# A change to a kernel

A Trainium2 kernel in raw Bass. Each change is traced through the code before it is run; then its result is given, and at the end why.

## The inputs

From the reference program:

~~~python
kernel_name = 'mk_xattn_ffn_d2_seqx_r4_3b4068'
~~~

The reference program's inputs, by name, type and shape:

~~~text
x: float32 [4, 512, 512]
ctx_1024: float32 [4, 512, 256]
fside_BxSx2_0: float32 [4, 512, 2]
L0_xattn_in_proj_w: float32 [512, 256]
L0_xattn_conv_w: float32 [512, 4]
L0_xattn_conv_b: float32 [512]
L0_xattn_x_proj_w: float32 [48, 512]
L0_xattn_dt_proj_w: float32 [512, 16]
L0_xattn_dt_proj_b: float32 [512]
L0_xattn_A_log: float32 [512, 16]
L0_xattn_D: float32 [512]
L0_ffn_weight: float32 [512, 512]
L0_ffn_scale: float32 [512]
L0_ffn_expert_masks: float32 [32, 512, 512]
L0_ffn_router_w: float32 [32, 512]
L1_xattn_Wq: float32 [512, 512]
L1_xattn_Wkv: float32 [256, 1024]
L1_xattn_Wout: float32 [512, 512]
L1_xattn_bout: float32 [512]
L1_ffn_gate_up_packed: int32 [2816, 64]
L1_ffn_gate_up_scales: float16 [4, 2816]
L1_ffn_down_packed: int32 [512, 176]
L1_ffn_down_scales: float16 [11, 512]
~~~

## The kernel

This version passes the check below. Parts that the changes do not touch are left out, as marked.

~~~python
import math
from contextlib import ExitStack
from dataclasses import dataclass
import concourse.bass as bass
from concourse import mybir
F32 = mybir.dt.float32
F16 = mybir.dt.float16
I32 = mybir.dt.int32
U32 = mybir.dt.uint32
ALU = mybir.AluOpType
ACT = mybir.ActivationFunctionType
AX = mybir.AxisListType
P = 128
B, S, D = 4, 512, 512
NT = S // P
TILES = B * NT
DT = D // P
# ... lines 18 to 20 left out
        self.eng, self.sem, self.n = eng, sem, 0
# ... lines 22 to 25 left out
    def wait(self, n=None):
        self.eng.wait_ge(self.sem, self.n if n is None else n)
    def link(self, ins):
        self.mark(ins)
        self.wait()
class Space:
    def __init__(self, nc, ctx, tag):
        self.nc, self.ctx, self.tag, self.sems = nc, ctx, tag, []
    def sb(self, name, shape, dt=F32):
        return self.ctx.enter_context(self.nc.sbuf_tensor(f"{self.tag}_{name}", shape, dt))
    def ps(self, name, shape, dt=F32):
        return self.ctx.enter_context(self.nc.psum_tensor(f"{self.tag}_{name}", shape, dt))
    def sem(self, name):
        s = self.ctx.enter_context(self.nc.semaphore(f"{self.tag}_{name}"))
        self.sems.append(s)
        return s
    def clear(self):
        nc = self.nc
        engines = (nc.sync, nc.tensor, nc.scalar, nc.vector, nc.gpsimd)
# ... lines 45 to 54 left out
def stage_ssm(nc, X, ident, scratch, ins):
    DC, CK = 4, 2
    DR, DS = 16, 16
    PAD = DC - 1
    W = 2
    HALVES = DT // W
    PER = HALVES * DS
# ... lines 62 to 70 stand in the diff
        ctxP = sb("ctxP", [P, B, CK, S + PAD])
        w_tap = sb("w_tap", [P, DC, CK, D])
        w_xp = sb("w_xp", [P, DT, DR + 2 * DS])
        w_dt = sb("w_dt", [DR, D])
        par = sb("par", [P, DT, DC + 3])
        negA = sb("negA", [P, DT, DS])
        skip = sb("skip", [P, DT, P])
        acc = sb("acc", [P, DT, S])
        u = sb("u", [P, 2, DT, S])
        du = sb("du", [P, 2, DT, S])
        delta = sb("delta", [P, 2, DT, S])
# ... lines 82 to 92 left out
        psI = ps("psI", [P, 2, S])
# ... lines 94 to 98 left out
        ctx_in = [sem(f"ctx_in{i}") for i in range(B)]
# ... lines 100 to 104 left out
        abs_done, relu_done, e_done, l_done, delta_done, du_done, z_done = (sem(n) for n in (
# ... lines 106 to 112 left out
        def steps(b, hh):
            return b * HALVES + hh + 1
# ... lines 115 to 131 left out
        with nc.Block() as block:
# ... lines 133 to 151 left out
            def _(pe):
                def convolve(nb, m):
                    e, i = divmod(m, DC * CK)
                    k, c = divmod(i, CK)
                    if i == 0:
# ... lines 157 to 163 stand in the diff
                        mm.then_inc(inproj, 1)
                def project_states(nb):
                    for e in range(DT):
                        pe.wait_ge(u_done, DT * nb + (e + 1 if nb == 0 and e >= 2 else max(e + 1, 2) if nb == 0 else DT))
                        mm = nc.tensor.matmul(psI[0:DR + 2 * DS, 0, :], w_xp[:, e, :], u[:, nb % 2, e, :], start=(e == 0), stop=(e == DT - 1))
                    mm.then_inc(xdbl_ps, 1)
# ... lines 170 to 176 stand in the diff
                        pe.wait_ge(y_done, W * half + w + 1)
                        for t in range(NT):
                            mm = nc.tensor.transpose(psY[:, w, t * P:(t + 1) * P], yo[:, w, t * P:(t + 1) * P], ident[:])
                        mm.then_inc(turned, 1)
                pe.wait_ge(ctx_in[0], 16)
# ... lines 182 to 191 left out
                for g, b, hh, n in passes():
                    j = hh * DS + n
                    half = b * HALVES + hh
                    if n == 0:
                        if half >= 1:
                            turn(half - 1)
                        for w in range(W):
                            if half >= 1:
# ... lines 200 to 217 stand in the diff
                        elif whole(g):
                            pe.wait_ge(hC_both, wholes(g + 1))
# ... lines 220 to 224 left out
            def _(act):
# ... lines 226 to 233 left out
                def gate_z(nb, t):
                    act.wait_ge(ln_done, 1)
                    nc.scalar.activation(zs[:, nb % 2, t, :], X4[:, nb, t, :], ACT.Silu, scale=rstd[:, nb * NT + t, :],
                                         bias=shift[:, nb * NT + t, :]).then_inc(z_done, 1)
                def keep_states(nb):
                    act.wait_ge(xdbl_ps, nb + 1)
                    if nb >= 1:
                        act.wait_ge(bc_out, 16 * nb)
                    nc.scalar.activation(xdbl[:], psI[0:DR + 2 * DS, 0, :], ACT.Copy).then_inc(xdbl_sb, 1)
                def send_states(nb):
                    act.wait_ge(xdbl_sb, nb + 1)
                    act.dma_start(scratch[nb], xdbl[DR:, :]).then_inc(bc_out, 16)
# ... lines 246 to 252 stand in the diff
                    nc.scalar.activation(part, part, ACT.Exp, scale=-1.0).then_inc(e_done, 1)
                    act.wait_ge(e_done, steps(nb, hh))
                    nc.scalar.activation(part, part, ACT.Ln, bias=1.0).then_inc(l_done, 1)
                act.dma_start(w_in, ins["in_proj_wT"].rearrange("(c p) e -> p c e", p=P)).then_inc(w_loaded, 16)
                act.dma_start(par[:], ins["channels"].rearrange("(c p) k -> p c k", p=P)).then_inc(par_in, 16)
# ... lines 258 to 271 left out
                for g, b, hh, n in passes():
# ... lines 273 to 275 left out
                    for w in range(W):
# ... lines 277 to 283 left out
                        nc.scalar.activation(dA[:, q % RA, :], delta[:, b % 2, e, :], ACT.Exp, scale=negA[:, e, n:n + 1]).then_inc(dA_done, 1)
                    if j == 1:
                        for e in range(W, DT):
                            split_step(b, e)
# ... lines 288 to 301 stand in the diff
                            keep_states(b + 1)
                            send_states(b + 1)
# ... lines 304 to 309 left out
            def _(pool):
# ... lines 311 to 320 left out
                def project(g):
                    pool.wait_ge(h_done, W * (g + 1))
                    if g >= RC:
                        pool.wait_ge(summed, W * (g - RC + 1))
                    nc.gpsimd.tensor_tensor(hC[:, 1, g % RC, :], dBu[:, g % RB, 1, :], BC[:, g % RING, 1, :], ALU.mult).then_inc(hC_done[1], 1)
# ... lines 326 to 332 left out
                for g in range(TOTAL):
                    if g + LEAD < TOTAL:
                        weigh_states(*order[g + LEAD])
                    if not whole(g):
                        project(g)
            @block.vector
            def _(dve):
                chain = Tally(dve, own)
# ... lines 341 to 348 stand in the diff
                    part = slice(hh * W, (hh + 1) * W)
                    nc.vector.tensor_tensor(du[:, nb % 2, part, :], delta[:, nb % 2, part, :], u[:, nb % 2, part, :], ALU.mult).then_inc(du_done, 1)
# ... lines 351 to 363 left out
                def project(g, w):
                    dve.wait_ge(h_done, W * g + w + 1)
                    if g >= RC:
                        dve.wait_ge(summed, W * (g - RC) + w + 1)
                    nc.vector.tensor_tensor(hC[:, w, g % RC, :], dA[:, (W * g + w) % RA, :], BC[:, g % RING, 1, :],
                                            ALU.mult).then_inc(hC_both if w else hC_done[0], 1)
                def gate_y(half):
                    b, hh = divmod(half, HALVES)
# ... lines 372 to 377 left out
                def add_results(half):
                    b, hh = divmod(half, HALVES)
# ... lines 380 to 400 left out
                for g, b, hh, n in passes():
# ... lines 402 to 405 left out
                    for w in range(W):
# ... lines 407 to 409 left out
                        nc.vector.tensor_tensor_scan(h, dA[:, q % RA, :], dBu[:, g % RB, w, :], 0.0, ALU.mult, ALU.add).then_inc(h_done, 1)
                    project(g, 0)
                    if whole(g):
                        project(g, 1)
                    if half >= 1 and n == 0:
# ... lines 415 to 427 stand in the diff
                            add_delta(b + 1, 0)
                        if j == 28:
                            weigh_u(b + 1, 0)
                gate_y(B * HALVES - 1)
                add_results(B * HALVES - 1)
# ... lines 433 to 435 left out
def make_identity(nc, tiles, sems):
# ... lines 437 to 445 left out
def stage_experts(nc, X, ident, ident16, gate, scratch, row_sems, shared, ahead, ins):
# ... lines 447 to 449 left out
    NW, SLOTS, XR = 21, 4, 4
    EARLY, SECOND = 6, 10
    SPARE = NW - TILES
    LAST = TILES - NT
    rows, results = scratch
    fetched, returned, mask_in = row_sems
    NS = len(mask_in)
    with ExitStack() as ctx:
        sp_ = Space(nc, ctx, "moe")
        sb, ps, sem = sp_.sb, sp_.ps, sp_.sem
        XP = sb("XP", [P, TILES, D])
        XST = sb("XST", [P, TILES, 2 * DT, P], F16)
        W = sb("W", [P, NW, DT * D], F16)
# ... lines 463 to 465 left out
        ctx0, Wkv, keys_in = ahead
# ... lines 467 to 495 left out
        psO = ps("psO", [P, SLOTS, D])
# ... lines 497 to 499 left out
        psT = psO[:, 0:2]
# ... lines 501 to 520 left out
        before = spare[:, 5632:5632 + TILES * E].rearrange("p (t e) -> p t e", e=E)
        psI = psO[:, 2, 0:TILES]
# ... lines 523 to 525 left out
        loaded, tern_in, consts, mv_done, rooted, xn_done, hi_done, lo_done = (sem(n) for n in (
# ... lines 527 to 529 left out
        cum, ranked, pos_done, tables, parts, evac, zeroed = (sem(n) for n in (
            "cum", "ranked", "pos_done", "tables", "parts", "evac", "zeroed"))
# ... lines 532 to 539 left out
        with nc.Block() as block:
# ... lines 541 to 784 left out
            def _(pe):
# ... lines 786 to 792 left out
                def score(b):
# ... lines 794 to 853 left out
def stage_attention(nc, X, ident, ident16, gate, results, ahead, late, ins):
    H, HD = 32, 16
    CK = 2
    AXES, HALF = 2, HD // 4
    FQ = AXES * HALF
    HW = 4 * HD
    NPAIR = H // 2
    HV = HD + 1
    G, NG = 4, H // 4
    SCALE = HD ** -0.5
    PI = math.pi
    NP_ = 4
# ... lines 866 to 868 left out
    with ExitStack() as ctx:
        a_ = Space(nc, ctx, "att")
        sb = a_.sb
        Wq = sb("Wq", [P, DT, D])
        ctx0, Wkv, keys_in = ahead
        freq = sb("freq", [P, FQ])
        ctxT = (ctx0, sb("ctx1", [P, CK, S]))
# ... lines 876 to 879 left out
        parts16 = sb("parts16", [P, 2, H, HW], F16)
        t_sin = sb("t_sin", [P, D])
        nm = sb("nm", [P, 3, NT, P], F16)
        pick = sb("pick", [P, 2, P], F16)
        stats = sb("stats", [P, TILES, 6])
        Pr = sb("Pr", [P, NP_, 2, S])
# ... lines 886 to 888 left out
        returned_to = (Pr[:, 2:4].rearrange("p i w s -> p (i w) s"), room[:, 0:NT * D].rearrange("p (t d) -> p t d", d=D),
                       room[:, NT * D:2 * NT * D].rearrange("p (t d) -> p t d", d=D),
                       words[:, 0:NT * D].bitcast(F32).rearrange("p (t d) -> p t d", d=D))
        back_in = [ctx.enter_context(nc.semaphore(f"att_back_in{k}")) for k in range(B)]
        wq_in, wout_in = (ctx.enter_context(nc.semaphore(f"att_{k}_in")) for k in ("wq", "wout"))
# ... lines 894 to 900 stand in the diff
        mx = sb("mx", [P, 3, NT, G])
        nmT = sb("nmT", [P, 3, S], F16)
        OT = sb("OT", [P, S])
        rec = sb("rec", [P, NT, G])
        ring = a_.ps("ring", [P, 3, S])
# ... lines 906 to 913 stand in the diff
        table4 = table[:].rearrange("p s w (b t) f -> p s w b t f", t=NT)
        KEYS = 1
# ... lines 916 to 922 stand in the diff
        PIECES = (("turn", 0), ("turn", 1), ("out", 0), ("out", 1), ("turn", 2), ("out", 2), ("out", 3), ("turn", 3),
                  ("out", 4), ("out", 5), ("out", 6), ("out", 7))
        def half(j):
            return slice(HW * (j % 2), HW * (j % 2) + HW)
        def row_order(j):
            return slice(2 * (j % 2) + j // 2, 2 * (j % 2) + j // 2 + 1)
        def slot_of(kt, n):
            return 2 * (kt // 2) + n % 2, 2 * (kt % 2) + n // 2
        def piece_at(s, n, ob):
            slot = (s + LEAD) * 2 + n // 2
            if ob is None or n % 2 == 0 or slot % 4 == 3 or slot // 4 * 3 + slot % 4 >= len(PIECES):
                return None
            return PIECES[slot // 4 * 3 + slot % 4]
        def steps():
            for s in range(-LEAD, STEPS + NT):
                yield s, divmod(s, NT), divmod(s + LEAD, NT)
# ... lines 939 to 952 left out
        for b in range(B):
# ... lines 954 to 956 left out
            order.extend(items)
        place = {item: r for r, item in enumerate(order)}
        marks = []
        def batch(b, ob, run):
# ... lines 961 to 968 stand in the diff
            h_turned, xo_done, o_proj, biased, added = (None if first else p_.sem(n) for n in ("h_turned", "xo_done", "o_proj", "biased", "added"))
            readded, rstd_done = (p_.sem(n) if first else None for n in ("readded", "rstd_done"))
            ORDER = KEYS_FIRST if first else MIXED
            dst = (QT, KT)
            if first:
                pos = OT[:, 2 * TILES * FQ:2 * TILES * FQ + TILES * AXES].rearrange("p (t a) -> p t a", a=AXES)
                ang, turns, turns_f = (x.rearrange("p (w t f) -> p w t f", w=2, t=TILES) for x in (
                    t_sin[:, 0:2 * TILES * FQ], t_sin[:, 2 * TILES * FQ:].bitcast(I32), OT[:, 0:2 * TILES * FQ]))
            pos_in, numbered, consts, mv_done, rooted, ang_done, sin_done = (p_.sem(n) if first else None for n in (
# ... lines 978 to 988 stand in the diff
                              v_proj=v_proj, rstd_done=rstd_done, consts=consts))
            def claim(pe, item):
                r = place[(b, *item)]
                if r >= 3:
                    of, kind, n = order[r - 3]
                    if kind == "proj":
                        pe.wait_ge(marks[of]["lo_done"], n + 1)
                    elif kind == "score":
                        pe.wait_ge(marks[of]["maxed"], n + 1)
# ... lines 998 to 1006 left out
            def project(pe, k):
                s, t = ORDER[k]
                rows = slice(t * P, (t + 1) * P)
                out = claim(pe, ("proj", k))
                if k == 0:
                    pe.wait_ge(ctx_in[b], 16)
                if first and k == 0:
                    pe.wait_ge(wkv_in, 16)
                if first and k == ORDER.index((0, 0)):
                    pe.wait_ge(wq_in, 16)
                if s == KEYS:
                    for c in range(CK):
                        mm = nc.tensor.matmul(out, ctxT[b % 2][:, c, rows], Wkv[:, c, 0:D], start=(c == 0), stop=(c == CK - 1))
                else:
                    pe.wait_ge(xT_done, t + 1)
                    for c in range(DT):
                        mm = nc.tensor.matmul(out, xT[:, c, rows], Wq[:, c, :], start=(c == 0), stop=(c == DT - 1))
                mm.then_inc(proj, 1)
            def on_sync(sp):
                def fetch_back(k):
                    sp.dma_start(returned_to[k], resT[:, k * NT:(k + 1) * NT, :]).then_inc(back_in[k], 16)
                if first:
# ... lines 1029 to 1035 left out
                    sp.dma_start(ctxT[1][:], ins["ctxT"][1].rearrange("(c p) s -> p c s", p=P)).then_inc(ctx_in[1], 16)
                if 1 <= b < B - 1:
                    sp.wait_ge(prev["proj"], LAST)
                    sp.wait_ge(prev["v_proj"], NT)
                    sp.dma_start(ctxT[(b + 1) % 2][:], ins["ctxT"][b + 1].rearrange("(c p) s -> p c s", p=P)).then_inc(ctx_in[b + 1], 16)
                if first:
                    sp.wait_ge(readded, TILES)
                else:
                    sp.wait_ge(late.gu_done, b)
                for k in range(PER):
# ... lines 1046 to 1055 stand in the diff
                    if t >= 2:
                        pe.wait_ge(xT_done, t - 1)
# ... lines 1058 to 1073 stand in the diff
                        if n == 0:
                            pe.wait_ge(prev["o_done"], NG)
                        for c in range(DT):
                            mm = nc.tensor.transpose(out[:, c * P:(c + 1) * P], heads[:, n, c * P:(c + 1) * P], ident[:])
                        mm.then_inc(h_turned, 1)
                    else:
                        t, w = divmod(n, 2)
                        if b == 1 and n == 0:
                            pe.wait_ge(wout_in, 32)
# ... lines 1083 to 1086 left out
                        mm.then_inc(o_proj, 1)
                def score(g, kt, n):
# ... lines 1089 to 1100 stand in the diff
                    mm.then_inc(nm_turned, 1)
                def key_scores(g, kt, pair):
                    i = (g * NT + kt) * 2 + pair
                    if kt == 0 and pair == 0:
                        pe.wait_ge(nmT_done, g + 1)
                    if first and i == 0:
# ... lines 1107 to 1113 stand in the diff
                        rows = half(w)
                        nc.tensor.matmul(psT[:, i % 2, w, :], KT[rows, g * G // 2 + pair, kt * P:(kt + 1) * P], QT[rows, g * G // 2 + pair, :], start=True, stop=False)
                    for w in (1 - pair, pair):
                        rows = half(w)
                        mm = nc.tensor.matmul(psT[:, i % 2, w, :], pick[rows, pair, :], nmT[rows, g % 3, :], start=False, stop=True)
# ... lines 1119 to 1128 left out
                def turn_results(g):
                    pe.wait_ge(ot_done, g + 1)
                    out = claim(pe, ("results", g))
                    for qt in range(NT):
                        mm = nc.tensor.transpose(out[:, qt * P:(qt + 1) * P], OT[:, qt * P:(qt + 1) * P], ident[:])
                    mm.then_inc(o_turned, 1)
                def project_first():
                    project(pe, 0)
                    project_values(0)
# ... lines 1138 to 1182 stand in the diff
                        score(m, mk, 0)
                    if here:
                        key_scores(g, kt, 0)
# ... lines 1186 to 1207 left out
            def on_scalar(act):
                def keep_turned(t):
                    act.wait_ge(turned, t + 1)
                    nc.scalar.activation(xT[:, :, t * P:(t + 1) * P], psX[:, t % 2, :].rearrange("p (c k) -> p c k", c=DT),
# ... lines 1212 to 1228 stand in the diff
                def send_maxima(g):
                    act.wait_ge(nm_turned, g + 1)
                    nc.scalar.activation(nmT[:, g % 3, :], bank(("maxima", g))[:, 0:S // 2].bitcast(F16), ACT.Copy).then_inc(nmT_done, 1)
                def keep_results(g):
                    act.wait_ge(av_done, NT * (g + 1))
                    if g >= 1:
                        act.wait_ge(o_turned, g)
                    elif b:
                        act.wait_ge(prev["o_turned"], NG)
                    nc.scalar.activation(OT[:], psO[:], ACT.Copy).then_inc(ot_done, 1)
                def keep_first():
                    act.wait_ge(ang_done, 1)
                    nc.scalar.activation(table[:, 1], ang, ACT.Sin).then_inc(sin_done, 1)
                    act.wait_ge(consts, 2)
                    keep_values(0)
                    high_parts(0)
                    keep_values(1)
# ... lines 1246 to 1284 stand in the diff
                    keep_next()
                for s, (g, kt), (m, mk) in steps():
                    for pair in range(2):
                        i = (g * NT + kt) * 2 + pair
                        if 0 <= g < NG:
                            act.wait_ge(st_done, i + 1)
                            if i >= NP_:
                                act.wait_ge(av_done, (i - NP_) // 2 + 1)
                            nc.scalar.activation(Pr[:, i % NP_], psT[:, i % 2], ACT.Exp).then_inc(exp_done, 1)
# ... lines 1294 to 1305 left out
            def on_vector(dve, chain):
# ... lines 1307 to 1311 left out
                def rotate(k):
# ... lines 1313 to 1317 left out
                    if k >= 1:
                        dve.wait_ge(rot_done, k)
                    elif b:
                        dve.wait_ge(prev["rot_done"], LAST)
                    chain.mark(nc.vector.tensor_tensor(t_sin[:].rearrange("p (h a w) -> p h a w", h=H, w=2), whole, sin, ALU.mult))
                    chain.link(nc.vector.tensor_tensor(whole, whole, cos, ALU.mult))
                    c2, s2 = (x.rearrange("p (a w) -> p a w", w=2) for x in (q, t_sin[:]))
                    chain.link(nc.vector.tensor_tensor(c2[:, :, 0], c2[:, :, 0], s2[:, :, 1], ALU.subtract))
# ... lines 1326 to 1332 stand in the diff
                    dve.wait_ge(biased, t + 1)
                    dve.wait_ge(o_proj, n + 1)
                    nc.vector.tensor_tensor(X4[:, ob, t, cols], X4[:, ob, t, cols], bank(("out", n))[:, 0:WIDE], ALU.add).then_inc(added, 1)
                def normalise(g):
# ... lines 1337 to 1340 left out
                    elif b:
                        dve.wait_ge(prev["o_done"], NG)
                    chain.link(nc.vector.reciprocal(rec[:], o[:, :, :, HD]))
                    if ob is not None and g == 0:
# ... lines 1345 to 1362 stand in the diff
                            chain.mark(nc.vector.bn_stats(stats[:, t, :], X[:, t, :]))
                    if g == NG - 1:
# ... lines 1365 to 1368 left out
                        nc.vector.tensor_scalar(mv[:, NT:, 1:2], mv[:, NT:, 1:2], LN_EPS, None, ALU.add).then_inc(mv_done, 1)
# ... lines 1370 to 1440 left out
                if first:
                    rotate_first()
# ... lines 1443 to 1461 stand in the diff
                        decode(g - NG + 2)
                    if first and kt == NT - 1:
                        row_stats(g)
            def on_gpsimd(pool):
                if first:
                    nc.gpsimd.iota(shift[:, 0:1], [[0, 1]], base=0, channel_multiplier=4).then_inc(numbered, 1)
                    nc.gpsimd.memset(V[:], 0.0).then_inc(consts, 1)
                    pool.wait_ge(consts, 1)
                    nc.gpsimd.memset(V[:, :, 0:H * HV].rearrange("p t (h e) -> p t h e", h=H)[:, :, :, HD:HV], 1.0).then_inc(consts, 1)
# ... lines 1471 to 1473 left out
                    pool.wait_ge(consts, 4)
                    for w in range(2):
                        for pair in range(2):
                            row = w * HW + 32 * pair
                            nc.gpsimd.memset(pick[row:row + 2, pair, :], 1.0).then_inc(consts, 1)
                if b == 1:
                    pool.wait_ge(prev["consts"], 8)
                if b:
                    pool.wait_ge(wout_in, 32)
# ... lines 1483 to 1488 stand in the diff
        with nc.Block() as block:
            @block.sync
# ... lines 1491 to 1524 left out
def late_tiles(nc, ctx):
    GU = 2 * 11 * P
    sb = Space(nc, ctx, "late").sb
    return Late(sb("Vgu", [P, DT, GU], F16), sb("words", [P, GU], I32), sb("sign", [P, GU // 2], I32), sb("shift", [P, 3], I32),
                sb("heads", [P, NT, D]), sb("xo", [P, DT, S]), sb("Wout", [P, DT, D]), sb("bout", [P, D]),
                ctx.enter_context(nc.semaphore("late_vals")), ctx.enter_context(nc.semaphore("late_gu_done")),
                [ctx.enter_context(nc.semaphore(f"late_chunk_in{i}")) for i in range(DT)])
# ... lines 1532 to 1535 left out
def stage_mlp(nc, X, ident, stored, late, ins, out):
# ... lines 1537 to 1544 left out
    with ExitStack() as ctx:
        m_ = Space(nc, ctx, "mlp")
        sb, sem = m_.sb, m_.sem
# ... lines 1548 to 1557 left out
        first = sb("first", [P, 2, S])
# ... lines 1559 to 1574 left out
        consts, own = sem("consts"), sem("own")
        h_turned, xo_done, o_proj, biased, o_added = (sem(n) for n in ("h_turned", "xo_done", "o_proj", "biased", "o_added"))
# ... lines 1577 to 1891 left out
def program(nc, ins, out):
    with ExitStack() as ctx:
        X = ctx.enter_context(nc.sbuf_tensor("X", [P, TILES, D], F32))
        ident = ctx.enter_context(nc.sbuf_tensor("ident", [P, P], F32))
        ident16 = ctx.enter_context(nc.sbuf_tensor("ident16", [P, P], F16))
# ... lines 1897 to 1903 left out
        rows = nc.dram_tensor("rows", (B * S, D), F32).ap()
        results = nc.dram_tensor("results", (B * S, D), F32).ap()
        make_identity(nc, (ident, ident16), id_done)
        stage_ssm(nc, X, ident, bc_rows, ins)
        XS = ctx.enter_context(nc.sbuf_tensor("XS", [P, 4, D], F32))
        tern = ctx.enter_context(nc.sbuf_tensor("tern", [P, DT * D], F16))
        keys_in = [ctx.enter_context(nc.semaphore(f"keys_in{i}")) for i in range(2)]
        Wkv = XS[:].rearrange("p (c h) d -> p c (h d)", c=2)
# ... lines 1912 to 1926 left out
~~~

## The check

Each version is built for the chip and then run in the instruction-level simulator with its race detector on. The run must end, and the outputs must be finite and agree with the reference within bounds. A version can fail by a data race, a semaphore race, a deadlock, NaN or inf, wrong values, a read of memory that it has not written, or a refusal by the build. The simulator fills memory that was never written with NaN and refuses most reads of bytes that still belong to an earlier tile.

## Change 1, to the kernel above

~~~diff
--- before.py
+++ after.py
@@ -62,9 +62,9 @@
     TOTAL = B * PER
     RING, RB, RA, RC = 5, 4, 4, 4
     LEAD = 2
-    FULL, FULL_LAST = 8, 4
+    FULL, FULL_LAST = 4, 4
     LAST = TOTAL - PER
-    STEP = 5
+    BEGIN, STEP = 4, 4
     with ExitStack() as ctx:
         sp_ = Space(nc, ctx, "ssm")
         sb, ps, sem = sp_.sb, sp_.ps, sp_.sem
@@ -157,7 +157,7 @@
                         if e >= 2:
                             pe.wait_ge(u_done, DT * nb + e - 1)
                         elif nb >= 1:
-                            pe.wait_ge(relu_done, DT * nb)
+                            pe.wait_ge(delta_done, HALVES * nb)
                     mm = nc.tensor.matmul(psI[:, e % 2, :], w_tap[:, k, c, e * P:(e + 1) * P], ctxP[:, nb, c, k:k + S],
                                           start=(i == 0), stop=(i == DC * CK - 1))
                     if i == DC * CK - 1:
@@ -170,7 +170,7 @@
                 def project_steps(nb, e):
                     pe.wait_ge(xdbl_sb, nb + 1)
                     if e >= 2:
-                        pe.wait_ge(relu_done, DT * nb + e - 1)
+                        pe.wait_ge(delta_done, steps(nb, 0))
                     nc.tensor.matmul(psI[:, e % 2, :], w_dt[:, e * P:(e + 1) * P], xdbl[0:DR, :], start=True, stop=True).then_inc(dtp, 1)
                 def turn(half):
                     for w in range(W):
@@ -200,18 +200,18 @@
                                 pe.wait_ge(added, W * (half - 1) + w + 1)
                             nc.tensor.matmul(psY[:, w, :], skip[:, hh * W + w, :], u[:, b % 2, hh * W + w, :], start=True, stop=False)
                     if b + 1 < B:
-                        if j == 0:
+                        if j == BEGIN:
                             pe.wait_ge(ctx_in[b + 1], 16)
                             pe.wait_ge(tap_done, DC)
                             pe.wait_ge(padded, 1)
                         for m in range(DT * DC * CK):
-                            if j == m // (DC * CK) * STEP + m % (DC * CK) * STEP // (DC * CK):
+                            if j == BEGIN + m // (DC * CK) * STEP + m % (DC * CK) * STEP // (DC * CK):
                                 convolve(b + 1, m)
                         if j == 21:
                             project_states(b + 1)
-                        if j == 23 or j == 25:
-                            project_steps(b + 1, j - 23)
-                            project_steps(b + 1, j - 22)
+                        if j == 23 or j == 28:
+                            for e in range(0 if j == 23 else W, W if j == 23 else DT):
+                                project_steps(b + 1, e)
                     for w in range(W):
                         if w == 0:
                             pe.wait_ge(hC_done[0], g + 1)
@@ -246,7 +246,8 @@
                 def split_step(nb, e):
                     act.wait_ge(dtp, DT * nb + e + 1)
                     nc.scalar.activation(acc[:, e, :], psI[:, e % 2, :], ACT.Abs, bias=par[:, e, DC + 1:DC + 2]).then_inc(abs_done, 1)
-                    nc.scalar.activation(delta[:, nb % 2, e, :], psI[:, e % 2, :], ACT.Relu, bias=par[:, e, DC + 1:DC + 2]).then_inc(relu_done, 1)
+                    act.wait_ge(abs_done, DT * nb + e + 1)
+                    nc.scalar.activation(psI[:, e % 2, :], psI[:, e % 2, :], ACT.Relu, bias=par[:, e, DC + 1:DC + 2]).then_inc(relu_done, 1)
                 def soften(nb, hh):
                     part = acc[:, hh * W:(hh + 1) * W, :]
                     act.wait_ge(abs_done, DT * nb + (hh + 1) * W)
@@ -288,14 +289,14 @@
                     if b == 0 and j == 3:
                         act.wait_ge(mv_done, 1)
                         nc.scalar.activation(rstd[:], mv[:, :, 1:2], ACT.Sqrt).then_inc(rooted, 1)
-                    if j == 5:
+                    if j == 3:
                         soften(b, 1)
                     if b == 0 and j == 10:
                         for t in range(NT):
                             gate_z(0, t)
                     if b + 1 < B:
-                        if j in (8, 13, 18, 22):
-                            e = (8, 13, 18, 22).index(j)
+                        if j in (11, 15, 19, 22):
+                            e = (11, 15, 19, 22).index(j)
                             gate_u(b + 1, e)
                             gate_z(b + 1, e)
                         if j == 24:
@@ -341,8 +342,8 @@
                 def add_delta(nb, hh):
                     dve.wait_ge(l_done, steps(nb, hh))
                     dve.wait_ge(relu_done, DT * nb + (hh + 1) * W)
-                    part = delta[:, nb % 2, hh * W:(hh + 1) * W, :]
-                    nc.vector.tensor_tensor(part, part, acc[:, hh * W:(hh + 1) * W, :], ALU.add).then_inc(delta_done, 1)
+                    part = slice(hh * W, (hh + 1) * W)
+                    nc.vector.tensor_tensor(delta[:, nb % 2, part, :], psI[:], acc[:, part, :], ALU.add).then_inc(delta_done, 1)
                 def weigh_u(nb, hh):
                     dve.wait_ge(delta_done, steps(nb, hh))
                     dve.wait_ge(u_done, DT * (nb + 1))
@@ -415,13 +416,13 @@
                         gate_y(half - 1)
                     if half >= 1 and n == 1:
                         add_results(half - 1)
-                    if b == 0 and j == 4:
+                    if b == 0 and j == 5:
                         dve.wait_ge(rooted, 1)
                         chain.link(nc.vector.reciprocal(rstd[:], rstd[:]))
                         nc.vector.scalar_tensor_tensor(out=shift[:], in0=mv[:, :, 0:1], scalar=-1.0, in1=rstd[:], op0=ALU.mult, op1=ALU.mult).then_inc(ln_done, 1)
-                    if j == 8:
+                    if j == 4:
                         add_delta(b, 1)
-                    if j == 9:
+                    if j == 6:
                         weigh_u(b, 1)
                     if b + 1 < B:
                         if j == 27:
@@ -894,7 +895,8 @@
         wkv_in = keys_in[1]
         resT = results.rearrange("(t p) d -> p t d", p=P)
         ctx_in = [keys_in[0], *(ctx.enter_context(nc.semaphore(f"att_ctx_in{k}")) for k in range(1, B))]
-        a_.sems.extend([*ctx_in[1:], *back_in, wq_in, wout_in])
+        stacked = [ctx.enter_context(nc.semaphore(f"att_stacked{k}")) for k in range(4)]
+        a_.sems.extend([*ctx_in[1:], *back_in, wq_in, wout_in, *stacked])
         V = sb("V", [P, NT, H * HV + 32 - HV])
         QT = sb("QT", [P, NPAIR, S], F16)
         KT = sb("KT", [P, NPAIR, S], F16)
@@ -906,8 +908,10 @@
         psT = a_.ps("psT", [P, 2, 2, S])
         psO = a_.ps("psO", [P, S])
         psX = psT[:, 0]
-        psV = psT[:, 1, 0, :]
-        psP = [x.bitcast(F16).rearrange("p (h k) -> p h k", h=8) for x in (psT[:, 1, 1, :], psO[:])]
+        psV = psT[:, 1]
+        parts = [x.rearrange("p (h x) -> p h x", h=H) for x in (
+            *(parts16[:, i].rearrange("p h x -> p (h x)") for i in range(2)),
+            *(Pr[:, i].rearrange("p w s -> p (w s)").bitcast(F16) for i in range(2, 4)))]
         X4 = X[:].rearrange("p (b t) d -> p b t d", t=NT)
         mv4 = mv[:].rearrange("p (b t) k -> p b t k", t=NT)
         rstd4 = rstd[:].rearrange("p (b t) k -> p b t k", t=NT)
@@ -916,7 +920,6 @@
         MIXED = ((KEYS, 0), (KEYS, 1), (0, 0), (KEYS, 2), (0, 1), (KEYS, 3), (0, 2), (0, 3))
         KEYS_FIRST = tuple((s, t) for s in (KEYS, 0) for t in range(NT))
         LAST = len(MIXED)
-        FILLS = 2
         STEPS = NT * NG
         LEAD = 6
         WIDE = D // 2
@@ -961,8 +964,8 @@
             p_ = Space(nc, ctx, f"att_{run}")
             prev = marks[b - 1] if b else None
             xn_done, turned, xT_done = (p_.sem(n) for n in ("xn_done", "turned", "xT_done"))
-            proj, v_proj, v_done, rot_done, hi_done, lo_done, parts, evac = (
-                p_.sem(n) for n in ("proj", "v_proj", "v_done", "rot_done", "hi_done", "lo_done", "parts", "evac"))
+            proj, v_proj, v_done, rot_done, hi_done, lo_done, twin_done = (
+                p_.sem(n) for n in ("proj", "v_proj", "v_done", "rot_done", "hi_done", "lo_done", "twin_done"))
             scored, maxed, nm_done, nm_turned, nmT_done, st_done, exp_done, av_done, ot_done, o_turned, o_done = (
                 p_.sem(n) for n in ("scored", "maxed", "nm_done", "nm_turned", "nmT_done", "st_done", "exp_done", "av_done", "ot_done", "o_turned", "o_done"))
             first = run == "first"
@@ -978,11 +981,16 @@
                 "pos_in", "numbered", "consts", "mv_done", "rooted", "ang_done", "sin_done"))
             def bank(item):
                 return ring[:, place[(b, *item)] % 3, :]
-            def rows_of(k, low):
-                rows = parts16[:, k % 2].rearrange("p h (r w d) -> p h r w d", r=2, w=2)
-                return rows[:, :, :, low, :] if ORDER[k][0] == KEYS else rows[:, :, low, :, :]
-            def twice(x):
-                return x.rearrange("p (h d) -> p h d", h=H).unsqueeze(2).broadcast_to([P, H, 2, HD])
+            def high_rows(k):
+                rows = parts[k % 4].rearrange("p h (r w d) -> p h r w d", r=2, w=2)
+                return rows[:, :, :, 0, :] if ORDER[k][0] == KEYS else rows[:, :, 0, :, :]
+            def low_rows(k, twin):
+                rows = parts[k % 4].rearrange("p h (r w d) -> p h r w d", r=2, w=2)
+                return rows[:, :, twin, 1, :] if ORDER[k][0] == KEYS else rows[:, :, 1, twin, :]
+            def heads_of(x):
+                return x.rearrange("p (h d) -> p h d", h=H)
+            def await_stacked(eng, k):
+                eng.wait_ge(stacked[k % 4], 16 * (LAST // 4 * b + k // 4 + 1))
             a_.sems.extend(p_.sems)
             marks.append(dict(lo_done=lo_done, maxed=maxed, nmT_done=nmT_done, o_done=o_done, xo_done=xo_done, added=added, av_done=av_done,
                               rot_done=rot_done, nm_done=nm_done, nm_turned=nm_turned, o_turned=o_turned, xn_done=xn_done, proj=proj,
@@ -1046,10 +1054,10 @@
                     sp.dma_start(words[k:P:PER, :], ins["gate_upT"][b * P // PER:(b + 1) * P // PER, :]).then_inc(late.chunk_in[b], 16)
             def on_tensor(pe):
                 def project_values(t):
-                    if t >= 1:
-                        pe.wait_ge(v_done, t)
+                    if t >= 2:
+                        pe.wait_ge(v_done, t - 1)
                     for c in range(CK):
-                        mm = nc.tensor.matmul(psV, ctxT[b % 2][:, c, t * P:(t + 1) * P], Wkv[:, c, D:], start=(c == 0), stop=(c == CK - 1))
+                        mm = nc.tensor.matmul(psV[:, t % 2, :], ctxT[b % 2][:, c, t * P:(t + 1) * P], Wkv[:, c, D:], start=(c == 0), stop=(c == CK - 1))
                     mm.then_inc(v_proj, 1)
                 def turn_rows(t):
                     pe.wait_ge(xn_done, t + 1)
@@ -1058,16 +1066,6 @@
                     for c in range(DT):
                         mm = nc.tensor.transpose(psX[:, t % 2, c * P:(c + 1) * P], xn[:, t, c * P:(c + 1) * P], ident[:])
                     mm.then_inc(turned, 1)
-                def turn_parts(k):
-                    pe.wait_ge(lo_done, k + 1)
-                    for f in range(FILLS):
-                        i = FILLS * k + f
-                        if i >= 2:
-                            pe.wait_ge(evac, i - 1)
-                        for h in range(8):
-                            pair = 8 * f + h
-                            mm = nc.tensor.transpose(psP[f][:, h, :], parts16[:, k % 2, 2 * pair:2 * pair + 2, :], ident16[:])
-                        mm.then_inc(parts, 1)
                 def project_out(kind, n):
                     out = claim(pe, (kind, n))
                     if kind == "turn":
@@ -1089,12 +1087,15 @@
                     i = (g * NT + kt) * NT + n
                     j, qt = slot_of(kt, n)
                     rows, pair = half(j), (g * G + j) // 2
-                    q_step = max(ORDER.index((0, qt)), ORDER.index((KEYS, NT - 1)))
-                    pe.wait_ge(evac, FILLS * q_step + pair // 8 + 1)
+                    if i == 0:
+                        for t in range(NT):
+                            await_stacked(pe, ORDER.index((KEYS, t)))
+                    if g == 0 and kt % 2 == 0 and n < 2:
+                        await_stacked(pe, ORDER.index((0, qt)))
                     out = claim(pe, ("score", i))
                     nc.tensor.matmul(out, QT[rows, pair, qt * P:(qt + 1) * P], KT[rows, pair, :], start=True, stop=True).then_inc(scored, 1)
                 def turn_maxima(g):
-                    pe.wait_ge(nm_done, g + 1)
+                    pe.wait_ge(nm_done, 2 * (g + 1))
                     v = claim(pe, ("maxima", g))[:, 0:S // 2].bitcast(F16)
                     for qt in range(NT):
                         mm = nc.tensor.transpose(v[:, qt * P:(qt + 1) * P], nm[:, g % 3, qt, :], ident16[:])
@@ -1107,7 +1108,6 @@
                         pe.wait_ge(consts, 8)
                     if i == 1:
                         pe.wait_ge(v_done, NT)
-                        pe.wait_ge(evac, FILLS * LAST)
                     if i >= 2:
                         pe.wait_ge(exp_done, i - 1)
                     for w in (1 - pair, pair):
@@ -1138,45 +1138,36 @@
                     project(pe, 1)
                     project_values(1)
                     project(pe, 2)
-                    turn_parts(0)
                     project(pe, 3)
                     project_values(2)
                     turn_rows(0)
                     turn_rows(1)
-                    turn_parts(1)
                     project(pe, 4)
                     turn_rows(2)
                     turn_rows(3)
-                    turn_parts(2)
                     project(pe, 5)
                     project_values(3)
-                    for k in range(3, LAST - 1):
-                        turn_parts(k)
-                        if k + 3 < LAST:
-                            project(pe, k + 3)
+                    project(pe, 6)
+                    project(pe, 7)
                 def project_next():
                     project_values(0)
+                    project_values(1)
                     turn_rows(0)
                     project(pe, 1)
                     turn_rows(1)
                     project(pe, 2)
                     turn_rows(2)
                     turn_rows(3)
-                    for k in range(LAST - 1):
-                        turn_parts(k)
-                        if k + 3 < LAST:
-                            project(pe, k + 3)
-                        if k == LAST - 3:
-                            project_values(1)
-                            project_values(2)
-                    project_values(3)
+                    for k in range(3, LAST):
+                        project(pe, k)
+                        if k == 4 or k == 6:
+                            project_values(k // 2)
                 if first:
                     project_first()
                 else:
                     project_next()
                 score(0, 0, 0)
                 score(0, 0, 1)
-                turn_parts(LAST - 1)
                 for s, (g, kt), (m, mk) in steps():
                     ahead, here, early = m < NG, 0 <= g < NG, s == -LEAD
                     if ahead and not early:
@@ -1212,17 +1203,20 @@
                                          ACT.Copy).then_inc(xT_done, 1)
                 def keep_values(t):
                     act.wait_ge(v_proj, t + 1)
-                    nc.scalar.activation(V[:, t, 0:H * HV].rearrange("p (h e) -> p h e", h=H)[:, :, 0:HD], psV.rearrange("p (h d) -> p h d", h=H), ACT.Copy).then_inc(v_done, 1)
+                    nc.scalar.activation(V[:, t, 0:H * HV].rearrange("p (h e) -> p h e", h=H)[:, :, 0:HD], psV[:, t % 2, :].rearrange("p (h d) -> p h d", h=H), ACT.Copy).then_inc(v_done, 1)
                 def high_parts(k):
                     act.wait_ge(rot_done, k + 1)
-                    if k >= 2:
-                        act.wait_ge(parts, FILLS * (k - 1))
-                    nc.scalar.activation(rows_of(k, 0), twice(bank(("proj", k))), ACT.Copy).then_inc(hi_done, 1)
-                def keep_parts(k):
+                    if k >= 4:
+                        await_stacked(act, k - 4)
+                    elif k == 2 and first:
+                        act.wait_ge(readded, NT)
+                    elif k == 2:
+                        act.wait_ge(prev["av_done"], NT * NG)
+                    nc.scalar.activation(high_rows(k), heads_of(bank(("proj", k))).unsqueeze(2).broadcast_to([P, H, 2, HD]), ACT.Copy).then_inc(hi_done, 1)
+                def stack_parts(k):
                     s, t = ORDER[k]
-                    for f in range(FILLS):
-                        act.wait_ge(parts, FILLS * k + f + 1)
-                        nc.scalar.activation(dst[s][:, 8 * f:8 * f + 8, t * P:(t + 1) * P], psP[f], ACT.Copy).then_inc(evac, 1)
+                    act.wait_ge(twin_done, k + 1)
+                    act.dma_start_transpose(dst[s][:, :, t * P:(t + 1) * P], parts[k % 4].rearrange("p h x -> p (h x)")).then_inc(stacked[k % 4], 16)
                 def keep_heads(t):
                     act.wait_ge(h_turned, t + 1)
                     nc.scalar.activation(xo[:, :, t * P:(t + 1) * P], bank(("turn", t)).rearrange("p (c k) -> p c k", c=DT), ACT.Copy).then_inc(xo_done, 1)
@@ -1246,39 +1240,37 @@
                     act.wait_ge(mv_done, 1)
                     nc.scalar.activation(rstd[:, 0:NT], mv[:, 0:NT, 1:2], ACT.Sqrt).then_inc(rooted, 1)
                     high_parts(1)
-                    keep_parts(0)
+                    stack_parts(0)
                     keep_values(2)
                     keep_turned(0)
                     keep_turned(1)
                     high_parts(2)
-                    keep_parts(1)
+                    stack_parts(1)
                     high_parts(3)
                     keep_turned(2)
                     keep_turned(3)
-                    keep_parts(2)
+                    stack_parts(2)
                     high_parts(4)
                     keep_values(3)
                     for k in range(3, LAST):
-                        keep_parts(k)
+                        stack_parts(k)
                         if k + 2 < LAST:
                             high_parts(k + 2)
                 def keep_next():
                     keep_values(0)
                     high_parts(0)
+                    keep_values(1)
                     keep_turned(0)
                     keep_turned(1)
                     keep_turned(2)
                     keep_turned(3)
                     high_parts(1)
                     for k in range(LAST):
-                        keep_parts(k)
+                        stack_parts(k)
                         if k + 2 < LAST:
                             high_parts(k + 2)
-                        if k == LAST - 3:
-                            keep_values(1)
-                            keep_values(2)
-                        if k == LAST - 2:
-                            keep_values(3)
+                        if k == 3 or k == 5:
+                            keep_values(k // 2 + 1)
                 if first:
                     keep_first()
                 else:
@@ -1326,7 +1318,8 @@
                     nc.vector.tensor_tensor(c2[:, :, 1], s2[:, :, 0], c2[:, :, 1], ALU.add).then_inc(rot_done, 1)
                 def low_parts(k):
                     dve.wait_ge(hi_done, k + 1)
-                    nc.vector.tensor_tensor(rows_of(k, 1), twice(bank(("proj", k))), rows_of(k, 0), ALU.subtract).then_inc(lo_done, 1)
+                    high = high_rows(k)[:, :, 0, :]
+                    nc.vector.tensor_tensor(low_rows(k, 0), heads_of(bank(("proj", k))), high, ALU.subtract).then_inc(lo_done, 1)
                 def add_projection(n):
                     t, w = divmod(n, 2)
                     cols = slice(w * WIDE, (w + 1) * WIDE)
@@ -1345,18 +1338,6 @@
                         dve.wait_ge(h_turned, NT)
                     nc.vector.tensor_tensor(heads[:].rearrange("p q (h d) -> p q h d", d=HD)[:, :, G * g:G * g + G, :], o[:, :, :, 0:HD],
                                             rec[:].unsqueeze(3).broadcast_to([P, NT, G, HD]), ALU.mult).then_inc(o_done, 1)
-                def keep_maxima(m):
-                    dve.wait_ge(maxed, (m + 1) * G * NT)
-                    if first and m == 0:
-                        dve.wait_ge(consts, 4)
-                    if m >= 3:
-                        dve.wait_ge(nm_turned, m - 2)
-                    elif b and m == 0:
-                        dve.wait_ge(prev["nm_turned"], NG)
-                    nm_hi, nm_lo = (nm[:, m % 3].rearrange("p t (j x) -> p t j x", j=G)[:, :, :, x] for x in range(2))
-                    chain.link(nc.vector.tensor_scalar(nm_hi, mx[:, m % 3], -1.0, None, ALU.mult))
-                    nc.vector.scalar_tensor_tensor(out=nm_lo, in0=mx[:, m % 3], scalar=-1.0, in1=nm_hi,
-                                                   op0=ALU.mult, op1=ALU.subtract).then_inc(nm_done, 1)
                 def row_stats(g):
                     if NG - 2 <= g < NG:
                         for t in range(NT + (g - NG + 2) * 6, NT + (g - NG + 2) * 6 + 6):
@@ -1443,19 +1424,19 @@
                 else:
                     rotate_next()
                 if b:
-                    dve.wait_ge(prev["nm_done"], NG)
+                    dve.wait_ge(prev["nm_done"], 2 * NG)
                 for s, (g, kt), (m, mk) in steps():
                     for n in range(NT):
                         if m < NG:
                             i = (m * NT + mk) * NT + n
                             j, qt = slot_of(mk, n)
+                            if m >= 3 and mk == 0 and n == 0:
+                                dve.wait_ge(nm_done, 2 * (m - 2))
                             dve.wait_ge(scored, i + 1)
-                            nc.vector.tensor_reduce(mx[:, m % 3, qt, row_order(j)], bank(("score", i)), AX.X, ALU.max).then_inc(maxed, 1)
+                            nc.vector.tensor_reduce(mx[:, m % 3, qt, row_order(j)], bank(("score", i)), AX.X, ALU.max, negate=True).then_inc(maxed, 1)
                         piece = piece_at(s, n, ob)
                         if piece and piece[0] == "out":
                             add_projection(piece[1])
-                    if mk == NT - 1 and m < NG:
-                        keep_maxima(m)
                     if kt == 1 and g >= 1:
                         normalise(g - 1)
                     if kt == 2 and NG - 2 <= g < NG:
@@ -1483,6 +1464,29 @@
                     pool.wait_ge(prev["xn_done"], NT)
                 for t in range(NT if ob is not None else 0):
                     nc.gpsimd.tensor_tensor(X4[:, ob, t, :], X4[:, ob, t, :], bout[:], ALU.add).then_inc(biased, 1)
+                if first:
+                    pool.wait_ge(consts, 8)
+                else:
+                    pool.wait_ge(biased, NT)
+                    pool.wait_ge(prev["nm_done"], 2 * NG)
+                for k in range(LAST):
+                    pool.wait_ge(lo_done, k + 1)
+                    if k >= 1:
+                        pool.wait_ge(twin_done, k)
+                    nc.gpsimd.tensor_copy(low_rows(k, 1), low_rows(k, 0)).then_inc(twin_done, 1)
+                pool.wait_ge(twin_done, LAST)
+                for m in range(NG):
+                    nm_hi, nm_lo = (nm[:, m % 3].rearrange("p t (j x) -> p t j x", j=G)[:, :, :, x] for x in range(2))
+                    pool.wait_ge(maxed, (m + 1) * G * NT)
+                    if m >= 3:
+                        pool.wait_ge(nm_turned, m - 2)
+                    elif b and m == 0:
+                        pool.wait_ge(prev["nm_turned"], NG)
+                    if m >= 1:
+                        pool.wait_ge(nm_done, 2 * m)
+                    nc.gpsimd.tensor_copy(nm_hi, mx[:, m % 3]).then_inc(nm_done, 1)
+                    pool.wait_ge(nm_done, 2 * m + 1)
+                    nc.gpsimd.tensor_tensor(nm_lo, mx[:, m % 3], nm_hi, ALU.subtract).then_inc(nm_done, 1)
             return project, (on_sync, on_tensor, on_scalar, on_vector, on_gpsimd)
         own = a_.sem("own")
         projects, programs = zip(*(batch(b, b - 1 if b else None, "first" if b == 0 else f"next{b}") for b in range(B)))
~~~

### Trace

**Step 1. Inventory, in diff order.**
- ssm constants: FULL 8→4, BEGIN=4, STEP 5→4. These set convolve pacing and the `whole(g)` cadence.
- convolve and project_steps: the PE waits move from `relu_done` to `delta_done`, on the psI banks.
- PE loop: convolve starts at j=4. project_steps runs e=0,1 at j=23 and e=2,3 at j=28.
- split_step: Relu now works in place in psI, after an `abs_done` wait.
- Scalar loop: soften(b,1) moves to j=3, gate_u/gate_z to 11, 15, 19, 22.
- Vector: add_delta reads psI[:] and runs at j=4. weigh_u runs at j=6 and the rstd work at j=5.
- Attention: four `stacked` semaphores. psV becomes two banks and psP goes. `parts` has four slots, two in parts16 and two in Pr[:,2:4].
- parts/evac are replaced by twin_done, with high_rows/low_rows and await_stacked.
- PE: turn_parts is removed. score gets new waits, nm_done counts by two, and key_scores loses its evac wait.
- Scalar: stack_parts issues DMA transposes into QT/KT.
- Vector: low_parts writes one copy, maxima are negated, keep_maxima goes.
- Pool: makes the twin copies and nm_hi/nm_lo.

**Step 2. convolve pacing.** For e=0, m=0..7 gives j=4,4,5,5,6,6,7,7. For e=1 it is j=8..11, for e=2 12..15, for e=3 16..19. gate_u at 11, 15, 19, 22 follows each `inproj`. At j=12, convolve e=2 waits `u_done` ≥ DT*nb+1, given by gate_u(e=0) on scalar at j=11, whose input finished on PE at j=7. No cycle appears there.

**Step 3. Can the new delta_done waits deadlock?** At j=4 PE needs `delta_done` ≥ HALVES*(b+1), which is add_delta(b,1), on vector at j=4. Vector's pass 4 needs `summed` only for pass 0, which PE has already issued. Its `l_done` comes from soften at scalar j=3, after split_step at j=1. At j=28 PE needs steps(b+1,0), given by vector at j=27. Both resolve. The prologue for batch 0 is left out, but the printed `if j == 1` loop does e=2,3 later, so add_delta(0,0) needs only e=0,1.

**Step 4. psI hazards.** Relu reads and writes psI[:, e%2] after abs_done DT*nb+e+1, so Abs has finished reading. add_delta waits `relu_done` ≥ DT*nb+(hh+1)*W, covering both banks. Operand shapes are [P,2,S] on all three sides, with a single PSUM input. The next PE writer of those banks is project_steps e=2, or convolve e=0/1, and each waits for `delta_done`. PE, scalar and vector are thus ordered on both banks.

**Step 5. whole(g) with FULL=4.** The definitions of whole and wholes are left out. FULL and FULL_LAST are now equal, so nothing printed suggests a miscount.

**Step 6. psV and project_values.** psV = psT[:,1] is two banks. t=0,1 write slots 0,1, and t=2 waits `v_done` ≥ 1, t=3 waits ≥ 2. In a later batch, could slot 1 still be read by the former batch's Exp? PE's former AV matmuls need those Exp results, so that reading is over. key_scores i=1 still waits `v_done` NT. The value order in keep_next (0, 1, then 2 after k=3 and 3 after k=5) meets project_values(2) and (3) without a cycle.

**Step 7. Ring and parts slots.** A proj bank is released at lo_done. high_parts and low_parts are its last readers, and the twin copy reads only SBUF. Slot k%4 is rewritten at k≥4 after await_stacked(k-4). For slot 2, `readded` NT covers the first batch, and `prev["av_done"]` 16 covers later ones. Each of these has its wait.

**Step 8. Transposes and pool operands.** parts[k%4] is [128, 2048] F16 and the destination is [128, 16, 128] F16: two-byte dtype, SBUF destination, issued from ACT, which is HWDGE. All printed transposing DMAs share that one stream. Pool touches only SBUF: low_rows, mx, nm. nm_lo = (-max) - nm_hi agrees with the negated reduce. nm_done reaches 2(m+1), as turn_maxima expects.

**Step 9. What removal took away.** Before, score waited `evac` ≥ FILLS*q_step + pair//8 + 1 for its own qt, and key_scores i=1 waited FILLS*LAST. Now QT is written by DMAs k = ORDER.index((0,qt)), and the only PE waits are:
`if i == 0: for t in range(NT): await_stacked(pe, ORDER.index((KEYS, t)))`
`if g == 0 and kt % 2 == 0 and n < 2: await_stacked(pe, ORDER.index((0, qt)))`
Does the second cover all four qt? slot_of returns (2*(kt//2)+n%2, 2*(kt%2)+n//2), unpacked as j, qt.
- kt=0: n=0,1 give qt=0; n=2,3 give qt=1.
- kt=1: n=0,1 give qt=2; n=2,3 give qt=3.
- kt=2: n=0,1 give qt=0 again.
The condition holds at kt=0 and kt=2 with n<2, so only for qt=0. qt=1, 2 and 3 are never awaited.

**Step 10. Does another wait cover them?** In the first batch KEYS_FIRST gives keys k=0..3 and queries k=4..7. PE awaits k=0,1,2,3,4. Scalar's high_parts(4..7) await k=0..3 only. No printed wait covers k=5,6,7. `twin_done` only precedes the issue of a DMA. The claim of the ring bank for score 2 follows `lo_done` or `maxed`, and neither marks a transpose landed.
Completion of k=4 proves nothing for k=5: the Trainium skill's DMA page says two DMAs on one queue are not ordered, and only the completion semaphore at its full count shows that data has landed. In later batches MIXED puts queries at 2, 4, 6, 7; keys cover 0, 1, 3, 5, so 6 and 7, issued after every awaited one, stay open.
So score(0,0,2), reading `QT[rows, pair, 128:256]`, is unordered against the transpose writing QT[:, :, 128:256]. kt=1 does the same for columns 256:512, and key_scores reads all of QT.

**Step 11. Consequences nearby.** Exp i=2 and i=3 write Pr[:,2] and Pr[:,3], which the k=6 and k=7 transposes read as parts[2] and parts[3]. That order could come only through PE's missing waits, so it is open too. A later batch's increment on stacked[1..3] may also overlap an unawaited earlier one. These come after the first QT read.

**Step 12. Weighing.** The ssm half appears ordered. The attention half lacks a wait between the query transposes for qt≥1 and the PE reads of QT, in the first batch on every schedule. The race detector should meet it at the first batch's score n=2. If the DMA is late, the bytes could also be unwritten QT, which makes a read of unwritten memory the second possibility. Stale values would be third. The forecast is a data race on QT.

Verdict before the run: it fails with a data race (chance of passing: 4 in 100).

### Result

The version failed with a data race.

~~~text
RaceCondition: Single-core race (core 0)
READ(att_QT) without proper synchronization with prior op WRITE(att_QT) that updates att_stacked1 to 32, but this READ only waited on att_stacked1 >= 16. The prior op is SDMA packets on HWDGE queue of Activation (qActDynamicHW) engines 0,1,2,3,4,5,6,7,8,9,10,11,12,13,14,15 (#13 on engine 0).
Prior Instruction I-14599 : ACT DmaTransposeAnt wait:S[att_first_twin_done]>=6 out=[dt.float16@att_QT_set+128:[[8192, 128], [512, 16], [1, 128]]] in=[dt.float16@att_parts16_set+2048:[[4096, 128], [1, 2048]]] tile_src_rows=16 tile_src_cols=128  update:S[att_stacked1]+=16
Current Instruction I-10726 :  PE Matmult wait:S[att_first_lo_done]>=8 out=[dt.float32@att_ring_set+512:[[1536, 128], [1, 512]]] in=[dt.float16@att_KT_set:[[8192, 64], [1, 512]], dt.float16@att_QT_set+128:[[8192, 64], [1, 128]]] start_tensor_calc=True stop_tensor_calc=True tile_size=(64, 128) tile_position=(0, 0)  update:S[att_first_scored]++1
~~~

## Trying a fix

Step 9 found this fault, and Step 10 its missing cover. The READ at `att_QT_set+128` is score n=2, qt=1, with only `att_stacked1` >= 16 from key k=1. The DmaTransposeAnt with `twin_done` >= 6 is k=5, which brings `att_stacked1` to 32.

~~~diff
--- before.py
+++ after.py
@@ -1091,5 +1091,5 @@
                         for t in range(NT):
                             await_stacked(pe, ORDER.index((KEYS, t)))
-                    if g == 0 and kt % 2 == 0 and n < 2:
+                    if g == 0 and kt < 2 and n % 2 == 0:
                         await_stacked(pe, ORDER.index((0, qt)))
                     out = claim(pe, ("score", i))
~~~

With `kt < 2` and `n % 2 == 0`, PE awaits qt 0, 1, 2, 3 before their first scores, hence all eight transposes per batch. That also orders the Exp writes to Pr and the next batch's increments. No deadlock is seen: all projections precede score 0, and ACT issues every transpose before its Exps. The remaining risk is a hidden second fault in later batches, whose first-use orders differ and which may not have run yet. Chance of passing: 82 in 100.

The patched version passed the check.

The pass confirms that the four query waits suffice for the simulator's check, and the feared second fault in later batches did not show; the patched version was not run on a chip. The patch cures the fault: each tile's wait stands before its first score, so no order beyond the needed is added. It gives up no part of the change, only the overlap that was the race. The check asks for no other mend; the lines that are left out cannot be judged here.

## Why change 1 failed

The deciding rule is in the Trainium skill's DMA page: a transfer is known to have landed only at its full completion count, and the completion of one DMA does not show that a later DMA's writes on the same queue have landed. Before the change, ACT copied the turned parts out of PSUM, and the `evac` wait before each score covered them; the new guard awaits only the query tile of qt=0. A chip could multiply with query data that has not landed; not run.

The trace in hindsight. The forecast was right, and steps 9 and 10 decided it.

Step 7 is false in "`prev["av_done"]` 16 covers later ones": NT * NG is 4 * 8 = 32, and that wait orders only the former batch's use of `Pr` as Exp results. It does not cover the former batch's transposes, which nobody awaited: in the failed version batch 1's `high_parts(1)` to `high_parts(3)` rewrite slots that the first batch's k=5, 6 and 7 transposes may still be reading. The four query waits of the patch close this too. Step 11's "stacked[1..3]" fits the first batch; in later batches k=5 is an awaited key tile and k=6 and 7 are the query tiles issued after every awaited one, so `stacked[2]` and `stacked[3]` are the open ones.

Step 5 rested on left-out definitions of `whole` and `wholes`; the pass of the patched version settles that doubt for the simulator. The doubt of step 11, Exp writing `Pr[:,2]` and `Pr[:,3]` under the k=6 and k=7 transposes, is gone from the patched version: PE awaits all four query tiles by kt=1 of group 0, ahead of the key scores.

To carry over. When a DMA with its own completion semaphore replaces an engine copy, tabulate the guard against the index function over all loop values, and check that every tile's full count is awaited before its first read, by the reader or by an engine whose later work the reader waits for.
